# Re-spacing side work in a fused adaLN transformer block: gain flooring, down-weight Hadamard folds, first-block normalisation and residual loads

A Trainium2 kernel in raw Bass, reviewed for correctness before it was run.

## The reference

~~~python
import numpy as np
import jax
import jax.numpy as jnp
def _softmax(x, axis=-1):
    return jax.nn.softmax(x, axis=axis)
def _gelu(x):
    return jax.nn.gelu(x, approximate=True)
def _silu(x):
    return jax.nn.silu(x)
def _sigmoid(x):
    return jax.nn.sigmoid(x)
def _layernorm(x, axis=-1, eps=1e-05):
    m = jnp.mean(x, axis=axis, keepdims=True)
    v = jnp.var(x, axis=axis, keepdims=True)
    return (x - m) / jnp.sqrt(v + eps)
def _scatter_add(tgt, idx, src, axis=0):
    return tgt.at[idx].add(src)
def _segment_sum(src, seg, n):
    return jax.ops.segment_sum(src, seg, n)
kernel_name = 'mk_adaln_d1_jaxref_r4_11f3d8'
def setup_inputs(seed: int=0):
    np.random.seed(seed)
    _w = jnp.asarray
    def _L0_attn_setup():
        import jax, jax.numpy as jnp
        import numpy as np
        H = 16
        D_MODEL = 512
        HEAD_DIM = D_MODEL // H
        B, S = (4, 512)
        key = jax.random.key(seed)
        ks = jax.random.split(key, 9)
        std = D_MODEL ** (-0.5)
        hidden_states = jax.random.normal(ks[0], (B, S, D_MODEL), dtype=jnp.float32)
        q_w = jax.random.normal(ks[1], (H * HEAD_DIM, D_MODEL), dtype=jnp.float32) * std
        k_w = jax.random.normal(ks[2], (HEAD_DIM, D_MODEL), dtype=jnp.float32) * std
        v_w = jax.random.normal(ks[3], (HEAD_DIM, D_MODEL), dtype=jnp.float32) * std
        o_w = jax.random.normal(ks[4], (D_MODEL, H * HEAD_DIM), dtype=jnp.float32) * std
        q_b = jnp.zeros((H * HEAD_DIM,), dtype=jnp.float32)
        k_b = jnp.zeros((HEAD_DIM,), dtype=jnp.float32)
        v_b = jnp.zeros((HEAD_DIM,), dtype=jnp.float32)
        o_b = jnp.zeros((D_MODEL,), dtype=jnp.float32)
        return {'hidden_states': hidden_states, 'q_w': q_w, 'q_b': q_b, 'k_w': k_w, 'k_b': k_b, 'v_w': v_w, 'v_b': v_b, 'o_w': o_w, 'o_b': o_b}
    _L0_attn_in = _L0_attn_setup()
    def _L0_ffn_setup():
        import jax, jax.numpy as jnp
        import numpy as np
        HIDDEN = 512
        INTER = 2048
        SCALE = 64.0
        def fwht(x):
            orig_shape = x.shape
            n = orig_shape[-1]
            x = x.reshape(-1, n)
            h = 1
            while h < n:
                x = x.reshape(-1, n // (2 * h), 2, h)
                a, b = (x[:, :, 0, :], x[:, :, 1, :])
                x = jnp.stack([a + b, a - b], axis=2).reshape(-1, n)
                h *= 2
            return (x / jnp.sqrt(jnp.asarray(n, x.dtype))).reshape(orig_shape)
        key = jax.random.key(seed)
        ks = jax.random.split(key, 8)
        inp = jax.random.normal(ks[0], (4, 512, HIDDEN), dtype=jnp.float32)
        SU_ug = jnp.where(jax.random.bernoulli(ks[1], 0.5, (HIDDEN,)), 1.0, -1.0).astype(jnp.float32)
        SU_dp = jnp.where(jax.random.bernoulli(ks[2], 0.5, (INTER,)), 1.0, -1.0).astype(jnp.float32)
        Wscale_ug = jax.random.uniform(ks[3], (2 * INTER,), jnp.float32, 0.5, 1.5)
        Wscale_dp = jax.random.uniform(ks[4], (HIDDEN,), jnp.float32, 0.5, 1.5)
        W_up = jax.random.normal(ks[5], (INTER, HIDDEN), dtype=jnp.float32) * 0.02
        W_gate = jax.random.normal(ks[6], (INTER, HIDDEN), dtype=jnp.float32) * 0.02
        W_down = jax.random.normal(ks[7], (HIDDEN, INTER), dtype=jnp.float32) * 0.02
        return {'input': inp, 'SU_ug': SU_ug, 'SU_dp': SU_dp, 'Wscale_ug': Wscale_ug, 'Wscale_dp': Wscale_dp, 'W_up': W_up, 'W_gate': W_gate, 'W_down': W_down}
    _L0_ffn_in = _L0_ffn_setup()
    _L0_c = _w((lambda *s: np.random.randn(*s).astype(np.float32) * 0.05)(4, 512))
    _L0_wmod = _w((lambda *s: np.random.randn(*s).astype(np.float32) * 0.05)(512, 6 * 512) * 512 ** (-0.5))
    _d = {'L0_attn_hidden_states': _L0_attn_in['hidden_states'], 'L0_attn_q_w': _L0_attn_in['q_w'], 'L0_attn_q_b': _L0_attn_in['q_b'], 'L0_attn_k_w': _L0_attn_in['k_w'], 'L0_attn_k_b': _L0_attn_in['k_b'], 'L0_attn_v_w': _L0_attn_in['v_w'], 'L0_attn_v_b': _L0_attn_in['v_b'], 'L0_attn_o_w': _L0_attn_in['o_w'], 'L0_attn_o_b': _L0_attn_in['o_b'], 'L0_ffn_SU_ug': _L0_ffn_in['SU_ug'], 'L0_ffn_SU_dp': _L0_ffn_in['SU_dp'], 'L0_ffn_Wscale_ug': _L0_ffn_in['Wscale_ug'], 'L0_ffn_Wscale_dp': _L0_ffn_in['Wscale_dp'], 'L0_ffn_W_up': _L0_ffn_in['W_up'], 'L0_ffn_W_gate': _L0_ffn_in['W_gate'], 'L0_ffn_W_down': _L0_ffn_in['W_down'], 'L0_c': _L0_c, 'L0_wmod': _L0_wmod}
    _x0 = _d['L0_attn_hidden_states']
    _d['L0_attn_hidden_states'] = jax.random.normal(jax.random.fold_in(jax.random.key(seed), 1), (4, 1024, 512), dtype=_x0.dtype)
    del _x0
    return _d
def reference(L0_attn_hidden_states, L0_attn_q_w, L0_attn_q_b, L0_attn_k_w, L0_attn_k_b, L0_attn_v_w, L0_attn_v_b, L0_attn_o_w, L0_attn_o_b, L0_ffn_SU_ug, L0_ffn_SU_dp, L0_ffn_Wscale_ug, L0_ffn_Wscale_dp, L0_ffn_W_up, L0_ffn_W_gate, L0_ffn_W_down, L0_c, L0_wmod):
    def _L0_attn_ref(hidden_states, q_w, q_b, k_w, k_b, v_w, v_b, o_w, o_b):
        import jax, jax.numpy as jnp
        import numpy as np
        H = 16
        D_MODEL = 512
        HEAD_DIM = D_MODEL // H
        B, S = (4, 512)
        b, s, _ = hidden_states.shape
        q = (hidden_states @ q_w.T + q_b).reshape(b, s, H, HEAD_DIM)
        k = hidden_states @ k_w.T + k_b
        v = hidden_states @ v_w.T + v_b
        scores = jnp.einsum('bqhd,bkd->bhqk', q, k) / HEAD_DIM ** 0.5
        causal = jnp.triu(jnp.ones((s, s), dtype=bool), k=1)
        scores = jnp.where(causal[None, None], -jnp.inf, scores)
        attn = jax.nn.softmax(scores.astype(jnp.float32), axis=-1).astype(q.dtype)
        out = jnp.einsum('bhqk,bkd->bqhd', attn, v).reshape(b, s, H * HEAD_DIM)
        return out @ o_w.T + o_b
    def _L0_ffn_ref(input, SU_ug, SU_dp, Wscale_ug, Wscale_dp, W_up, W_gate, W_down):
        import jax, jax.numpy as jnp
        import numpy as np
        HIDDEN = 512
        INTER = 2048
        SCALE = 64.0
        def fwht(x):
            orig_shape = x.shape
            n = orig_shape[-1]
            x = x.reshape(-1, n)
            h = 1
            while h < n:
                x = x.reshape(-1, n // (2 * h), 2, h)
                a, b = (x[:, :, 0, :], x[:, :, 1, :])
                x = jnp.stack([a + b, a - b], axis=2).reshape(-1, n)
                h *= 2
            return (x / jnp.sqrt(jnp.asarray(n, x.dtype))).reshape(orig_shape)
        n = SU_ug.shape[0]
        x = input.reshape(-1, n)
        x = fwht(x * SU_ug) / SCALE
        x_up = x @ W_up.T * (Wscale_ug[:INTER] * SCALE)
        x_gate = x @ W_gate.T * (Wscale_ug[INTER:] * SCALE)
        x = jax.nn.silu(x_gate) * x_up
        x = fwht(x * SU_dp) / SCALE
        x = x @ W_down.T * (Wscale_dp * SCALE)
        return x.reshape(input.shape)
    x = L0_attn_hidden_states
    mod = (_silu(L0_c) @ L0_wmod).reshape(L0_c.shape[0], 6, 1, -1)
    sa, ca, ga, sb, cb, gb = (mod[:, 0], mod[:, 1], mod[:, 2], mod[:, 3], mod[:, 4], mod[:, 5])
    ga = (2 * (ga >= 0) - 1) * jnp.maximum(jnp.abs(ga), 0.25)
    gb = (2 * (gb >= 0) - 1) * jnp.maximum(jnp.abs(gb), 0.25)
    h = _layernorm(x, axis=-1) * (1 + ca) + sa
    x = x + ga * _L0_attn_ref(h, L0_attn_q_w, L0_attn_q_b, L0_attn_k_w, L0_attn_k_b, L0_attn_v_w, L0_attn_v_b, L0_attn_o_w, L0_attn_o_b)
    h = _layernorm(x, axis=-1) * (1 + cb) + sb
    x = x + gb * _L0_ffn_ref(h, L0_ffn_SU_ug, L0_ffn_SU_dp, L0_ffn_Wscale_ug, L0_ffn_Wscale_dp, L0_ffn_W_up, L0_ffn_W_gate, L0_ffn_W_down)
    return x
_drawn_inputs = setup_inputs
def setup_inputs(seed=0):
    import zlib
    import numpy as np
    out = dict(_drawn_inputs(seed))
    spreads = {'L0_attn_q_b': (0.0, 0.8),
     'L0_attn_k_b': (0.0, 0.8),
     'L0_attn_v_b': (0.0, 0.343),
     'L0_attn_o_b': (0.0, 0.312)}
    factors = {'L0_ffn_Wscale_ug': 5.083, 'L0_ffn_Wscale_dp': 7.478}
    for name, (base, spread) in spreads.items():
        noise = np.random.default_rng([zlib.crc32(name.encode()), seed]).standard_normal(out[name].shape)
        drawn = base * np.exp(spread * noise) if base else spread * noise
        out[name] = jnp.asarray(drawn.astype(out[name].dtype))
    for name, factor in factors.items():
        out[name] = (out[name] * factor).astype(out[name].dtype)
    return out
~~~

## The kernel before

This version passed the check below.

Parts that the change does not touch are left out, as marked.

~~~python
import concourse.bass as bass
from concourse import mybir
from contextlib import ExitStack
F32 = mybir.dt.float32
F32R = mybir.dt.float32r
ALU = mybir.AluOpType
ACT = mybir.ActivationFunctionType
AX = mybir.AxisListType
P = 128
D = 512
KT = D // P
HEADS = 16
HD = D // HEADS
GROUPS = KT
FF = 2048
FT = FF // P
HALF = 512
SCALE = HD ** -0.5
EPS = 1e-5
BIG = 2.0 ** 100
UNITS = [
    [(0, 0, 512, 0)], [(1, 128, 384, 0), (3, 384, 128, 384)], [(2, 256, 256, 0), (6, 768, 256, 256)],
    [(0, 512, 512, 0)], [(1, 512, 512, 0)], [(2, 512, 512, 0)],
    [(3, 512, 512, 0)], [(4, 512, 512, 0)], [(5, 640, 384, 0), (7, 896, 128, 384)],
]
NU = len(UNITS)
PART_ENDS, PARTS_OF_HEAD = (4, 8), 2
TRIANGLES = {u: [col for kt, q0, _, col in parts if q0 == kt * P]
             for u, parts in enumerate(UNITS) if any(q0 == kt * P for kt, q0, _, _ in parts)}
BLOCKS_AT = {(kt, q0 // P + n): (u, col + n * P) for u, parts in enumerate(UNITS) for kt, q0, w, col in parts for n in range(w // P)}
PAIRS, FIRST_UNITS = 4, 3
SUMMED_UNITS = (4, 5, 6, 7)
PR_SLOTS = 2 * FIRST_UNITS + (NU - FIRST_UNITS) + 2
FIRST_PART_UNITS = 6
WEIGHED = [
    [(0, 0, (0, 4)), (1, 0, (1, 5)), (2, 0, (2, 6)), (3, 0, (3, 7)), (0, "sum", ((0, 3), (6, 7))), (1, "sum", ((0, 2), (6, 6))),
     (2, 1, (2, 6)), (3, 1, (3, 7)), (0, "sum", ((1, 3),)), (1, 1, (1, 5)), (2, 2, (2, 6)), (3, 2, (3, 7)), (0, 1, (4,)), (0, 2, (4,)),
     (1, 2, (5,)), (2, 6, (6,)), (3, 6, (7,))],
    [(0, 3, (4,)), (1, 3, (5,)), (2, 3, (6,)), (3, 3, (3, 7)), (0, 4, (4,)), (1, 4, (5,)), (2, 4, (6,)), (0, "sum", ((3, 3), (5, 7))),
     (1, 5, (5,)), (2, 5, (6,)), (3, 4, (7,)), (1, "sum", ((1, 2), (5, 6))), (2, "sum", ((0, 1), (5, 5))), (3, 5, (7,)),
     (0, "sum", ((2, 3), (7, 7))), (3, 7, (7,)), (1, "sum", ((2, 2), ("all", 6))), (2, "sum", ((1, 1), ("all", 5))),
     (3, "sum", ((0, 0), ("all", 4))), (0, "sum", (("all", 7),))],
]
SLOTS = [
    [(3, 0, 512, 0)], [(4, 0, 512, 0)], [(5, 0, 512, 0)], [(6, 0, 512, 0)], [(7, 0, 512, 0)], [(7, 512, 512, 0)],
    [(6, 512, 384, 0), (0, 0, 128, 384)], [(2, 0, 384, 0), (4, 512, 128, 384)], [(5, 512, 256, 0), (1, 0, 256, 256)],
]
NS = len(SLOTS)
FIRST_PART = {qt: i for i, parts in enumerate(SLOTS) for qt, k0, _, _ in parts if qt >= 4 and k0 == 0}
AHEAD = 2
STATS = {(1, 4): 0, (1, 8): 1, (2, 4): 2, (2, 8): 3, (3, 4): 4, (3, 8): 5, (4, 4): 6, (4, 8): 7}
ROOT_STEP = 5
NORM_ROWS = {(6, 1): 0, (6, 4): 1, (6, 7): 2, (7, 1): 3, (7, 4): 4, (7, 7): 5, (8, 2): 6, (8, 6): 7}
OUT_TILES = {5: {2: 0, 6: 1}, 6: {2: 2, 6: 3}, 7: {2: 4, 6: 5}, 8: {2: 6, 6: 7}}
BIAS_STEP, BIAS_UNIT = 4, 7
ROWS = {(9, 4): (0, 0), (9, 8): (0, 1), (10, 4): (0, 2), (10, 8): (0, 3), (11, 4): (1, 0), (11, 8): (1, 1), (12, 4): (1, 2), (12, 8): (1, 3)}
KV_STEP = 13
TOP_UNIT, FIRST_WEIGHED = 2, 6
STACK_UNITS = (3, 7)
FIRST_PARTS, LATER_PARTS = (0, 1), (2, 5, 3, 4)
PART_ROWS = 32
PART_BANKS = (2, 7)
BESIDE_MAXIMA = {("max", 0, 2 * k + 1): k for k in range(KT)}
FIRST_TOP_UNIT = 6
SHIFTS_STEP, SHIFTS_UNIT = 1, 4
FLOOR_STEP, FLOORS = 6, 5
PROJECTION_STEPS = (1, 5)
FOLDS = [("across", left, u) for left, us in ((18, (4, 8)), (17, (4, 8)), (16, (4, 8)), (15, (2, 4, 6, 8)), (14, (4, 8)), (13, (4, 8)), (12, (4, 8))) for u in us]
FOLDS += [("along", left, u) for left, us in ((10, (4, 8)), (9, (4, 8)), (8, (4, 8)), (7, (2, 4, 6, 8)), (6, (4, 8)), (5, (4, 8)), (4, (4, 8))) for u in us]
FOLD_RING = 4
BLOCK_IN, STAT_LEFT, NORM_LEFT, CROSS_LEFT, CAST_LEFT = 7, 6, 5, 2, 1
TURNS, HADS = [(4, 6), (3, 4), (3, 6), (3, 8)], [(1, 1), (1, 3), (1, 5), (1, 7)]
X_STEP, STATS_STEP, DEV_STEP, NORM_STEP, CROSS_STEP, HI_STEP = 1, 4, 5, 5, 8, 10
TURN_STEPS, HAD_STEPS = {6: (0, 1), 7: (2, 3)}, {11: (0, 1), 12: (2, 3)}
TAIL_TILES = {3: 0, 4: 1, 5: 2, 8: 3, 9: 4, 10: 5, 13: 6, 14: 7}
NT = HALF // P
UG_RING, D_RING = 3, 4
STORE_AFTER, LOAD_BEFORE, FIRST_LOADS = 1, 1, 4
PLAIN = 2
FIRST_HALVES = PLAIN * FT
ITEMS, TOKENS = 7, HALF // 2
UP_FIRST, UP_SECOND, UP_LAST, BOTH, SECONDS, ALL_GATE, GATE_FIRST = 0, 1, 3, 5, 4, 6, 2
BOTH_BANK, GATES_BANK = 2, 3
ADDED, BOTH_ADDED, GATES_ADDED, PART_ADDED, FIRST_ADDED, FIRST_MULTIPLIED = 5, 1, 2, 3, 4, 5
HALVES_RING = 3
INPUT_STEPS = {13: (0, 1, 3), 14: (4, 5, 6), 15: (2,)}
INPUT_SUMS = {2: 0, 4: 1, 5: 2, 6: 3}
SUMS_MADE = {4: 1, 5: 2, 6: 3, 2: 4}
def probs_slot(H, u):
    return H % 2 * FIRST_UNITS + u if u < FIRST_UNITS else FIRST_UNITS + u
def output_place(t):
    return (PAIRS - 1 - t % PAIRS) * 2 + t // PAIRS
def feature(g):
    return (g - 2) % FT if g >= FIRST_HALVES else g % FT
def side_work(H, heads):
    b, n = divmod(H, HEADS)
    left = heads - H
    begin, units, ends = [], [[] for _ in range(NU)], [[] for _ in range(NU)]
    if n % 4 == 1 and H + 3 < heads:
        begin = [("q", (H + 3) // 4, h) for h in range(2)]
    if 0 < H < heads - 1:
        units[TOP_UNIT].append(("top", H + 1))
    if 0 < H < heads - AHEAD:
        for i in range(NS):
            units[i].append(("max", H + AHEAD, i))
    if H == 0:
        for place, key in enumerate([("max", 1, i) for i in range(NS)] + [("max", 2, i) for i in range(NS)]):
            units[place // 2].append(key)
        units[FIRST_TOP_UNIT].append(("top", 1))
    if H == SHIFTS_STEP:
        units[SHIFTS_UNIT].append(("shifts",))
    if b:
        for u, t in OUT_TILES.get(n, {}).items():
            units[u].insert(0, ("out", b - 1, t))
    if H - n + HEADS < heads:
        for u in range(NU):
            if (n, u) in ROWS:
                ends[u].append(("rows", b + 1, *ROWS[n, u]))
        if n == KV_STEP:
            units[2].insert(0, ("kv", b + 1, 0))
            units[5].insert(0, ("kv", b + 1, 1))
            units[8].append(("v", b + 1))
    for kind in ("across", "along"):
        for i, (_, at, u) in enumerate(f for f in FOLDS if f[0] == kind):
            if at == left:
                ends[u].append((kind, i))
    for kind, where in (("turn", TURNS), ("had", HADS)):
        for k, (at, u) in enumerate(where):
            if at == left:
                ends[u].append((kind, k))
    return begin, units, ends
def side_before():
    order = [("rows", 0, 0, k) for k in range(KT)] + [("rows", 0, 1, 0), ("rows", 0, 1, 1), ("q", 0, 0)]
    order += [("rows", 0, 1, 2), ("rows", 0, 1, 3), ("kv", 0, 0), ("q", 0, 1), ("kv", 0, 1)]
    return order + [("max", 0, i) for i in range(NS)] + [("top", 0), ("v", 0)]
def side_places(B):
    order = side_before()
    for H in range(B * HEADS):
        begin, units, ends = side_work(H, B * HEADS)
        order += begin + [key for u in range(NU) for key in units[u] + ends[u]]
    return {key: place for place, key in enumerate(order)}
class Chain:
    def __init__(self, engine, sem):
        self.engine, self.sem, self.base, self.n = engine, sem, 0, 0
# ... lines 145 to 148 left out
def program(nc, io, B, S):
    TT = S // P
    assert S == 2 * HALF and TT == 8 and B > 1
    x1_dram = nc.dram_tensor("x1_dram", (B, TT, P, D), F32).ap()
    gains_dram = nc.dram_tensor("gains_dram", (2, B, D), F32).ap()
    inverse_dram = nc.dram_tensor("inverse_sums_dram", (4, S), F32).ap()
    qw_dram = nc.dram_tensor("qw_split_dram", (GROUPS, P, 2, KT, P), F32).ap()
    across_dram = nc.dram_tensor("down_across_dram", (FF, D), F32).ap()
    down_dram = nc.dram_tensor("down_split_dram", (FF, 2, D), F32).ap()
    items_dram = nc.dram_tensor("upgate_items_dram", (FT, P, 2, ITEMS, 2 * P), F32).ap()
    dram = dict(x1=x1_dram, gains=gains_dram, inverse=inverse_dram, qw=qw_dram, across=across_dram, down=down_dram, items=items_dram)
    ctx = ExitStack()
    with ctx:
        def sem(name):
            return ctx.enter_context(nc.semaphore(name))
        def place(stack, name, shape, dt=F32):
            return stack.enter_context(nc.sbuf_tensor(name, shape, dt))
        banks = ctx.enter_context(nc.psum_tensor("banks", [P, 8, HALF], F32))
        K = dict(
# ... lines 168 to 171 left out
        with ExitStack() as s:
            A = dict(
# ... lines 174 to 180 left out
                x1xr=place(s, "x1_and_residual", [P, 4, D]), ga=place(s, "gain_row", [P, D]),
                ob=place(s, "output_bias", [P, D]), across=place(s, "across", [P, P]),
                kvb=place(s, "kvb", [P, 1]), qb=place(s, "qb_group", [P, 1]),
                m1=place(s, "max_all", [P, 8]), nm=place(s, "neg_max", [P, 2 * 8], F32R), mr=place(s, "neg_max_rows", [16, 2, P], F32R),
# ... lines 185 to 187 left out
        with ExitStack() as s:
            place(s, "under_fold", [P, 2 * KT * S])
            W = dict(fold=place(s, "fold_split", [P, 2, 2, D], F32R))
            with ExitStack() as first:
                W["raw"] = place(first, "fold_raw", [P, FOLD_RING, D])
            W["again"] = place(s, "fold_again", [P, FOLD_RING, D])
            W["across"] = A["across"]
        with ExitStack() as s:
            place(s, "under_q_split", [P, 2 * KT * S + TT * D + 2 * KT * P + S + 2 * S + 2 * KT * P + 2 * HALF + HALF])
            Z = dict(q_split=place(s, "q_weights_split", [P, 2, KT, D], F32R))
# ... lines 198 to 204 left out
        with ExitStack() as s:
            F = dict(
# ... lines 207 to 220 left out
        with ExitStack() as s:
            place(s, "under_items", [P, 2 * NT * D + 2 * KT * HALF + 2 * KT * HALF + KT * HALF])
            N = dict(wq=[place(s, f"items_ring{n}", [P, 2, ITEMS, 2 * P], F32R) for n in range(2)])
# ... lines 224 to 256 left out
def phase(nc, io, dram, B, S, sem, banks, K, A, W, Z, F, N):
    TT = S // P
    ALL = B * HEADS
    BLOCKS = B * S // HALF
    STEPS = BLOCKS * FT
    x1_dram, gains_dram, inverse_dram, qw_dram = dram["x1"], dram["gains"], dram["inverse"], dram["qw"]
    across_rows, down_rows, items_dram = dram["across"], dram["down"], dram["items"]
    ident, had, mod, eps, scratch, su, sug = (K[n] for n in ("ident", "had", "mod", "eps", "scratch", "su", "sug"))
    T = dict(x=A["x"], st6=A["st6"], mv=A["mv"], rs=A["rs"], x_in=[sem(f"x_in{t}") for t in range(TT)],
             stats_ready=sem("stats_ready"), sd_ready=sem("sd_ready"), rs_ready=sem("rs_ready"), xn_ready=sem("xn_ready"), first_xn=sem("first_xn"))
    SLOTS_SCORE, SLOTS_SIDE = 3, 4
# ... lines 268 to 273 left out
    x1, xr = x1xr[:, 0:2, :], x1xr[:, 2:4, :]
    raw, fold, again, across = W["raw"], W["fold"], W["again"], W["across"]
    fx1, xn, hs, hb, fht = F["x1"], F["xn"], F["hs"], F["hb"], F["ht"]
    ugr, wr, dr, sg, y, ys, gbw, out_sb = (F[n] for n in ("ugr", "wr", "dr", "sg", "y", "ys", "gbw", "out_sb"))
# ... lines 278 to 359 left out
    with nc.Block() as block:
        @block.sync
        def _(sp):
# ... lines 363 to 423 left out
                if g - UG_RING >= FIRST_HALVES - FT:
                    sp.wait_ge(items_lo, g - UG_RING - (FIRST_HALVES - FT) + 1)
                    sp.wait_ge(weights_summed, g - UG_RING - (FIRST_HALVES - FT) + 1)
                sp.dma_start(ugr[g % UG_RING][:], io["w_ug"][g % FT]).then_inc(ug_in[g % UG_RING], 16)
            def load_items(n):
                if n == 2:
                    sp.wait_ge(ug_done, FIRST_HALVES)
                    for half in range(2):
                        sp.wait_ge(items_out[half], 16 * (FT // 2 - 1))
                if n == HALVES_RING + 1:
                    sp.wait_ge(items_out[0], 16 * FT // 2)
                    sp.wait_ge(products_made, ITEMS)
                if n == FT:
                    sp.wait_ge(items_out[1], 16 * FT // 2)
                if n >= HALVES_RING + 2:
                    sp.wait_ge(products_made, ITEMS * (n - HALVES_RING + 1))
                r = (n - 2) % HALVES_RING
                sp.dma_start(wq[r][:].bitcast(F32), items_dram[feature(FIRST_HALVES + n)]).then_inc(items_in[r], 16)
            def load_down(g):
                if g == 0:
                    sp.wait_ge(scored, ALL * NU)
                    for n in range(2):
                        sp.wait_ge(fold_out[n], 16 * FT)
                if g >= D_RING:
                    sp.wait_ge(d_done, g - D_RING + 1)
                sp.dma_start(dr[g % D_RING][:].bitcast(F32), down_rows[feature(g) * P:(feature(g) + 1) * P]).then_inc(d_in[g % D_RING], 16)
            def store_block(blk):
                b, h = divmod(blk, 2)
                for t in range(NT):
                    sp.wait_ge(out_ready, blk * NT + t + 1)
                    sp.dma_start(io["out"][b, h * NT + t], out_sb[:, t, :]).then_inc(stored, 16)
            def network(g):
                blk, f = divmod(g, FT)
                if g + UG_RING < FIRST_HALVES:
                    load_upgate(g + UG_RING)
                if 2 <= g + 2 < STEPS and g:
                    load_down(g + 2)
                if FIRST_HALVES + 2 <= g + HALVES_RING < STEPS:
                    load_items(g + HALVES_RING - FIRST_HALVES)
                if f == X_STEP:
                    if blk:
                        store_block(blk - 1)
                    if blk + 1 < BLOCKS:
                        load_block(blk + 1)
                if blk == 0 and f in TAIL_TILES:
                    store_tile(B - 1, TAIL_TILES[f])
                if g == FT - 1:
                    sp.wait_ge(x1_ready, B * TT)
                    sp.dma_start(gbw[:], gains_dram[1:2].to_broadcast([P, B, D])).then_inc(gbw_in, 16)
            def step(H):
                b, n = divmod(H, HEADS)
                begin, _, _ = side_work(H, ALL)
                if H > 4 and H % 4 == 1:
                    spread_inverses(H // 4 - 1)
                for key in begin:
                    side_taken(sp, key)
                if H + 3 < ALL:
                    load_stack(H + 3)
                if H + 1 < ALL:
                    load_max(H + 1)
                if begin and begin[0][1] + 1 < ALL // 4:
                    fetch_group(begin[0][1] + 1)
                if ALL - H == BLOCK_IN:
                    load_block(0)
                if H:
                    gather(H - 1)
                if H == FLOOR_STEP + 1:
                    sp.wait_ge(gains_ready, 1)
                    for gain in range(2):
                        sp.dma_start(gains_dram[gain], gains[gain * PART_ROWS:gain * PART_ROWS + B]).then_inc(gains_out, 16)
                if b and n == 2:
                    load_gains(b - 1)
                    load_residual(b - 1, 0)
                    load_residual(b - 1, 1)
                if b:
                    for t in OUT_TILES.get(n, {}).values():
                        store_tile(b - 1, t)
                if b == 0 and n < TT // 2 and B > 1:
                    for t in (2 * n, 2 * n + 1):
                        load_rows(1, t)
                if n >= KV_STEP and b + 2 < B:
                    for t in range(3 * (n - KV_STEP), min(TT, 3 * (n - KV_STEP) + 3)):
                        load_rows(b + 2, t)
                left = ALL - H
                if left == BLOCK_IN:
                    load_upgate(0)
                if left == AHEAD + 1:
                    for i in range(NS - SLOTS_SIDE, NS):
                        side_taken(sp, ("max", ALL - 1, i))
                    load_upgate(1)
            def begin():
                wmv = io["wmod"].rearrange("(k p) (m n) -> m p k n", p=P, n=D)
                wmk = io["wmod"].rearrange("(k p) (m n) -> k p m n", p=P, n=D)
                def load_part(m):
                    sp.dma_start(wm[m], wmv[m]).then_inc(wm_in[m], 16)
                sp.dma_start(ct, io["cT"]).then_inc(c_in, 16)
                for t in range(TT // 2):
                    sp.dma_start(x[:, t, :], io["x"][0, t]).then_inc(x_in[t], 16)
                for k in range(KT):
                    for m in FIRST_PARTS:
                        sp.dma_start(wm[m][:, k, :], wmk[k, :, m, :]).then_inc(wm_first_in[k], 16)
                for t in range(TT // 2, TT):
                    sp.dma_start(x[:, t, :], io["x"][0, t]).then_inc(x_in[t], 16)
                sp.dma_start(q_raw, io["qwT"].rearrange("(k p) n -> p k n", p=P)).then_inc(qw_raw_in, 16)
                for r in range(3):
                    sp.dma_start(kv_raw[:, :, r * HD:(r + 1) * HD], io["kwT"].rearrange("(k p) n -> p k n", p=P)).then_inc(kvw_in, 16)
                sp.dma_start(kv_raw[:, :, 96:P], io["vwT"].rearrange("(k p) n -> p k n", p=P)).then_inc(kvw_in, 16)
                sp.dma_start(qb[:], io["qb"][0]).then_inc(qw_in, 16)
                load_part(2)
                for r in range(3):
                    sp.dma_start(kvb[r * HD:(r + 1) * HD, :], io["kb"]).then_inc(kvb_in, 16)
                sp.dma_start(kvb[96:P, :], io["vb"]).then_inc(kvb_in, 16)
                load_part(5)
                sp.wait_ge(part_done, 1)
                load_part(3)
                load_part(4)
                for h in range(2):
                    side_taken(sp, ("q", 0, h))
                for H in range(3):
                    load_stack(H)
                sp.wait_ge(qw_split_ready, KT)
                for G in range(GROUPS):
                    sp.dma_start(qw_dram[G], q_split[:, :, :, G * P:(G + 1) * P].bitcast(F32)).then_inc(qw_out, 16)
                load_max(0)
                for to, of in ((had_raw, io["had"]), (su[:, 0:KT], io["su_ug"]), (su[:, KT:], io["su_dp"]), (sug[:], io["ws_ug"]),
                               (wsd, io["ws_dp"].to_broadcast([B, D]))):
                    sp.dma_start(to, of).then_inc(small_in, 16)
                sp.dma_start(ow_raw[:], io["owT"].rearrange("(k p) n -> p k n", p=P)).then_inc(ow_in, 16)
                sp.wait_ge(qw_out, 16 * GROUPS)
                fetch_group(1)
            begin()
            for H in range(ALL):
                step(H)
            gather(ALL - 1)
            sp.wait_ge(pv_done, ALL * PARTS_OF_HEAD)
            load_down(0)
            load_upgate(2)
            spread_inverses(ALL // 4 - 1)
            load_down(1)
            load_down(2)
            load_gains(B - 1)
            for t in range(2):
                load_residual(B - 1, t)
            for n in range(2):
                sp.wait_ge(gathered[n], 80 * ALL // 2)
# ... lines 569 to 575 left out
        def _(act):
# ... lines 577 to 609 left out
            def load_fold(kind, i):
                if kind == "across":
                    if i == 0:
                        act.dma_start(across[:], io["across"]).then_inc(across_in, 16)
                    act.dma_start(raw[:, i % FOLD_RING, :], io["w_down"].rearrange("(q j) n -> j q n", j=FT)[i]).then_inc(fold_in[i % FOLD_RING], 16)
                else:
# ... lines 616 to 619 left out
            def store_fold(key):
                kind, i = key
                side_taken(act, key)
                if kind == "across":
                    act.dma_start(across_rows.rearrange("(q j) n -> j q n", j=FT)[i], fold[:, i % 2, 0, :].bitcast(F32)).then_inc(fold_out[i % 2], 16)
                else:
                    act.dma_start(down_rows[i * P:(i + 1) * P], fold[:, i % 2].bitcast(F32)).then_inc(fold_out[i % 2], 16)
            def fold_halves(key):
                kind, i = key
                use = (FT if kind == "along" else 0) + i
                r = side_filled(act, key)
                if i + FOLD_RING < FT:
                    load_fold(kind, i + FOLD_RING)
                if use >= 2:
                    act.wait_ge(fold_out[i % 2], 16 * (use // 2))
                if kind == "across":
                    nc.scalar.activation(fold[:, i % 2, 0, :].bitcast(F32), side[:, r, :], ACT.Copy).then_inc(side_free[r], 1)
                else:
                    nc.scalar.activation(fold[:, i % 2, 0, :], side[:, r, :], ACT.Copy, scale=su[:, KT + i:KT + i + 1]).then_inc(fold_hi, 1)
            def fold_transfers(H, u):
                for kind in ("across", "along"):
                    for i, (_, left, at) in enumerate(f for f in FOLDS if f[0] == kind):
                        if (ALL - left) * NU + at + STORE_AFTER == H * NU + u:
                            store_fold((kind, i))
                        if kind == "across" and i < FOLD_RING and (ALL - H, u) == (FOLDS[0][1] + 1, FIRST_LOADS + i):
                            load_fold(kind, i)
                        if kind == "along" and i == 0 and (ALL - left) * NU == H * NU + u + LOAD_BEFORE:
                            for first in range(FOLD_RING):
                                load_fold(kind, first)
# ... lines 649 to 765 left out
            def side_step(keys):
                for key in keys:
                    if key[0] == "rows":
                        modulate(key)
                    elif key[0] in ("across", "along"):
                        fold_halves(key)
                    elif key[0] == "turn":
# ... lines 773 to 797 left out
            def step(H):
# ... lines 799 to 807 left out
                for u in range(NU):
# ... lines 809 to 827 left out
                    fold_transfers(H, u)
                    left = ALL - H
                    if left == CROSS_LEFT and u == 6:
                        round_crossed(0, range(KT))
                    if (left, u) == (CAST_LEFT, 2):
                        cast_upgate(0)
            def copy_parts(n, rows):
# ... lines 835 to 945 left out
        def _(dve):
# ... lines 947 to 1032 left out
            def block_inverses(nb):
                dve.wait_ge(sd2_ready, nb + 1)
                chain.link(nc.vector.reciprocal(F["rs"][:, 1, :], F["rs"][:, 0, :]))
            def block_rows(nb, t):
                nc.vector.tensor_scalar(xn[:, t, :], fx1[nb % 2][:, t, :], F["mv"][:, t, 0:1], F["rs"][:, 1, t:t + 1],
                                        ALU.subtract, ALU.mult).then_inc(xn2_ready, 1)
# ... lines 1039 to 1167 left out
            def around(g):
# ... lines 1169 to 1173 left out
                if f == NORM_STEP:
                    block_inverses(nb)
                    for t in range(NT):
                        block_rows(nb, t)
                if f in (CROSS_STEP, CROSS_STEP + 1):
                    cross(nb, f - CROSS_STEP)
# ... lines 1180 to 1226 left out
                weighted(g)
                if 0 <= made < FT:
                    rest_of_sums(made)
                if g == 1:
                    for half in range(2):
                        scale_group(ALL // 4 - 1, half)
                if g in (0, 2):
                    for half in range(2):
                        split_group(ALL // 4 - 2 + g // 2, half)
                if f == 0 and blk:
                    outputs(blk - 1)
                if ahead:
                    around(g)
            def side_step(keys):
                for key in keys:
                    if key[0] == "rows":
                        split_rows(key)
                    elif key[0] == "q":
                        split_queries(key)
                    elif key[0] == "out":
                        project_tile(key)
                    elif key[0] == "along":
                        fold_rest(key)
                    elif key[0] == "shifts":
                        shifts(key)
                    elif key[0] == "had":
                        had_rest(0, key[1], side[:, slot(key)[0], :]).then_inc(side_free[slot(key)[0]], 1)
                    elif key[0] == "max":
                        reduce_slot(key)
                        if key[2] == NS - 1:
                            negate_maxima(key[1])
            def step(H):
                b, n = divmod(H, HEADS)
                begin, units, ends = side_work(H, ALL)
                G = H // 4 - 1
                if H % 4 == 1 and H > 4:
                    if begin and G:
                        for half in range(2):
                            scale_group(G - 1, half)
                    invert_sums(G)
                    if begin and G:
                        for half in range(2):
                            split_group(G - 1, half)
                if H in PROJECTION_STEPS:
                    for k in range(2):
                        projection_weights(2 * PROJECTION_STEPS.index(H) + k)
                side_step(begin)
                for u in range(NU):
                    side_step(units[u])
                    side_step(ends[u])
                    if u in PART_ENDS:
                        for key in (key for before in units[u - 4:u + 1] for key in before if key[0] == "out"):
                            project_rest(key)
                    if n == KV_STEP and b + 1 < B and u in STACK_UNITS:
                        stack_keys(b + 1, STACK_UNITS.index(u))
                    prepare(H, u)
                    if H % 4 == 1 and not begin and u == PART_ENDS[0]:
                        for half in range(2):
                            scale_group(G - 1, half)
                    if H % 4 == 1 and not begin and u == PART_ENDS[1]:
                        for half in range(2):
                            split_group(G - 1, half)
                    if b + 1 < B:
                        if (n, u) in STATS:
                            layer_norm_statistics(nc, dve, chain, T, b + 1, STATS[n, u])
                        if (n, u) == (ROOT_STEP, 2):
                            layer_norm_inverses(nc, dve, chain, T, b + 1)
                    left = ALL - H
                    if left == STAT_LEFT and 3 <= u < 3 + NT:
                        block_statistics(0, u - 3)
                    if (left, u) == (NORM_LEFT, 3):
                        block_inverses(0)
                    if left == NORM_LEFT and 4 <= u < 4 + NT:
                        block_rows(0, u - 4)
                    if left == CROSS_LEFT and u in (1, 4):
                        cross(0, u // 3)
                    if left == CROSS_LEFT and u in (7, 8):
                        crossed_rest(0, (2 * u - 14, 2 * u - 13))
                    if (left, u) == (CAST_LEFT, 4):
                        split_upgate(0)
            def split(hi, lo, raw):
                chain.link(nc.vector.tensor_copy(hi, raw))
                return nc.vector.tensor_tensor(lo, raw, hi.bitcast(F32), ALU.subtract)
            def shifts(key):
                r = side_filled(dve, key)
                for n in range(2):
                    last = nc.vector.scalar_tensor_tensor(out=mod[:, 2 + n], in0=side[:, r, n * KT * B:(n + 1) * KT * B].rearrange("p (k b) -> p k b", k=KT),
                                                          scalar=float(n), in1=su[:, 0:KT].unsqueeze(2).to_broadcast([P, KT, B]),
                                                          op0=ALU.add, op1=ALU.mult)
                last.then_inc(side_free[r], 1)
            def early():
                nc.vector.memset(cs, 0.0).then_inc(cs_clear, 1)
                nc.vector.memset(eps[:], EPS)
                nc.vector.memset(kst[96:98, :, :].bitcast(F32), 1.0)
                first_statistics(0, range(TT // 2))
                first_aggregates(0, first_stats)
                first_inverses(0, first_sd, first_rs)
                first_statistics(1, range(TT // 2, TT - 1))
                dve.wait_ge(shifts_done, 1)
                for n in range(2):
                    last = nc.vector.tensor_scalar(mod[:, n], shift_banks[:, n], float(n), None, ALU.add)
                last.then_inc(mod_ready, 1)
                first_statistics(1, [TT - 1])
                first_aggregates(1, T["stats_ready"])
            def first_statistics(h, tiles):
                for t in tiles:
                    dve.wait_ge(x_in[t], 16)
                    last = nc.vector.bn_stats(T["st6"][:, t, :], x[:, t, :])
                if t % (TT // 2) == TT // 2 - 1:
                    chain.link(last)
            def first_aggregates(h, done):
                for t in range(h * TT // 2, (h + 1) * TT // 2):
                    last = nc.vector.bn_aggr(T["mv"][:, t, :], T["st6"][:, t, :])
                last.then_inc(done, 1)
            def first_inverses(h, deviations, done):
                at = slice(h * TT // 2, (h + 1) * TT // 2)
                dve.wait_ge(deviations, 1)
                nc.vector.reciprocal(T["rs"][:, 1, at], T["rs"][:, 0, at]).then_inc(done, 1)
                dve.wait_ge(done, 1)
                for t in range(h * TT // 2, TT if h else 2):
                    nc.vector.tensor_scalar(x[:, t, :], x[:, t, :], T["mv"][:, t, 0:1], T["rs"][:, 1, t:t + 1],
                                            ALU.subtract, ALU.mult).then_inc(T["first_xn"], 1)
            def floor(stage):
                g = part_rows[1][both]
                if stage == 0:
                    dve.wait_ge(part_copied, 2)
                    dve.wait_ge(small_in, 80)
                    chain.link(nc.vector.tensor_scalar(signs, g, 0.0, 2.0, ALU.is_ge, ALU.mult))
                elif stage == 1:
                    chain.link(nc.vector.tensor_scalar(signs, signs, 1.0, None, ALU.subtract))
                elif stage == 2:
                    chain.link(nc.vector.scalar_tensor_tensor(out=sizes, in0=g, scalar=-1.0, in1=g, op0=ALU.mult, op1=ALU.max))
                elif stage == 3:
                    chain.link(nc.vector.scalar_tensor_tensor(out=gains, in0=sizes, scalar=0.25, in1=signs, op0=ALU.max, op1=ALU.mult))
                else:
                    last_rows = gains[PART_ROWS:PART_ROWS + B]
                    nc.vector.tensor_tensor(last_rows, last_rows, wsd, ALU.mult).then_inc(gains_ready, 1)
            def projection_weights(k):
                if k == 0:
                    dve.wait_ge(ow_in, 16)
                chain.link(nc.vector.tensor_copy(ow[:, 0, k, :], ow_raw[:, k, :]))
                nc.vector.tensor_tensor(ow[:, 1, k, :], ow_raw[:, k, :], ow[:, 0, k, :].bitcast(F32), ALU.subtract)
            def prepare(H, u):
                if (H, u) == (0, NU - 1):
                    dve.wait_ge(small_in, 80)
                    nc.vector.tensor_scalar(su[:, KT:], su[:, KT:], float(FF) ** -0.5, None, ALU.mult)
                    chain.link(nc.vector.tensor_scalar(su[:, 0:KT], su[:, 0:KT], float(D) ** -0.5, None, ALU.mult))
                    nc.vector.tensor_copy(had[:], had_raw).then_inc(had_ready, 1)
                if H == FLOOR_STEP and u < FLOORS:
                    floor(u)
            early()
# ... lines 1378 to 1394 left out
        def _(pe):
# ... lines 1396 to 1467 left out
            def fold_tile(key):
                kind, i = key
                if kind == "across":
                    pe.wait_ge(across_in, 16)
                    pe.wait_ge(fold_in[i % FOLD_RING], 16 * (i // FOLD_RING + 1))
                    r = side_slot(key)
                    last = nc.tensor.matmul(side[:, r, :], across[:], raw[:, i % FOLD_RING, :], start=True, stop=True)
                else:
                    pe.wait_ge(fold_in[i % FOLD_RING], 16 * ((FT + i) // FOLD_RING + 1))
# ... lines 1477 to 1603 left out
            def side_step(keys):
                for key in keys:
# ... lines 1606 to 1615 left out
                    elif key[0] == "top":
                        max_top(key)
                    elif key[0] in ("across", "along"):
                        fold_tile(key)
                    elif key[0] == "shifts":
# ... lines 1621 to 1734 left out
def kernel(**inputs):
# ... lines 1736 to 1740 left out
    B, S, _ = x.shape
# ... lines 1742 to 1745 left out
    arrays = dict(
# ... lines 1747 to 1755 left out
        w_down=lay(a["ffn_W_down"].T),
        had=hadamard(P), across=lay(np.kron(hadamard(FT), np.eye(P // FT, dtype=np.float32))),
    )
    nc = bacc.Bacc("TRN2", target_bir_lowering=False, num_devices=1)
    io = {k: nc.dram_tensor(f"in_{k}", v.shape, mybir.dt.from_np(v.dtype), kind="ExternalInput").ap() for k, v in arrays.items()}
    io["out"] = nc.dram_tensor("out", (B, S // P, P, D), F32, kind="ExternalOutput").ap()
# ... lines 1762 to 1765 left out
~~~

## The change

The change evens out the work that runs beside the attention heads. The 32 down-weight fold tiles go to a steady two per head step, starting a step earlier in each pass, instead of bunching four into one step. The gain floor moves from step 6 to step 13. The first feed-forward block's four normalisation tiles are spread over two steps, and the residual loads come one step later, so that no step has an overfull Vector or DMA queue.

~~~diff
--- before.py
+++ after.py
@@ -62,14 +62,15 @@
 PART_BANKS = (2, 7)
 BESIDE_MAXIMA = {("max", 0, 2 * k + 1): k for k in range(KT)}
 FIRST_TOP_UNIT = 6
 SHIFTS_STEP, SHIFTS_UNIT = 1, 4
-FLOOR_STEP, FLOORS = 6, 5
+FLOOR_STEP, FLOORS = 13, 5
 PROJECTION_STEPS = (1, 5)
-FOLDS = [("across", left, u) for left, us in ((18, (4, 8)), (17, (4, 8)), (16, (4, 8)), (15, (2, 4, 6, 8)), (14, (4, 8)), (13, (4, 8)), (12, (4, 8))) for u in us]
-FOLDS += [("along", left, u) for left, us in ((10, (4, 8)), (9, (4, 8)), (8, (4, 8)), (7, (2, 4, 6, 8)), (6, (4, 8)), (5, (4, 8)), (4, (4, 8))) for u in us]
+FOLDS = [("across", left, u) for left in range(19, 11, -1) for u in (4, 8)]
+FOLDS += [("along", left, u) for left in range(11, 3, -1) for u in (4, 8)]
 FOLD_RING = 4
 BLOCK_IN, STAT_LEFT, NORM_LEFT, CROSS_LEFT, CAST_LEFT = 7, 6, 5, 2, 1
+NORM_TILES = {(5, 4): 0, (5, 7): 1, (4, 1): 2, (4, 4): 3}
 TURNS, HADS = [(4, 6), (3, 4), (3, 6), (3, 8)], [(1, 1), (1, 3), (1, 5), (1, 7)]
 X_STEP, STATS_STEP, DEV_STEP, NORM_STEP, CROSS_STEP, HI_STEP = 1, 4, 5, 5, 8, 10
 TURN_STEPS, HAD_STEPS = {6: (0, 1), 7: (2, 3)}, {11: (0, 1), 12: (2, 3)}
 TAIL_TILES = {3: 0, 4: 1, 5: 2, 8: 3, 9: 4, 10: 5, 13: 6, 14: 7}
@@ -492,8 +493,9 @@
                     for gain in range(2):
                         sp.dma_start(gains_dram[gain], gains[gain * PART_ROWS:gain * PART_ROWS + B]).then_inc(gains_out, 16)
                 if b and n == 2:
                     load_gains(b - 1)
+                if b and n == 3:
                     load_residual(b - 1, 0)
                     load_residual(b - 1, 1)
                 if b:
                     for t in OUT_TILES.get(n, {}).values():
@@ -1295,10 +1297,10 @@
                     if left == STAT_LEFT and 3 <= u < 3 + NT:
                         block_statistics(0, u - 3)
                     if (left, u) == (NORM_LEFT, 3):
                         block_inverses(0)
-                    if left == NORM_LEFT and 4 <= u < 4 + NT:
-                        block_rows(0, u - 4)
+                    if (left, u) in NORM_TILES:
+                        block_rows(0, NORM_TILES[left, u])
                     if left == CROSS_LEFT and u in (1, 4):
                         cross(0, u // 3)
                     if left == CROSS_LEFT and u in (7, 8):
                         crossed_rest(0, (2 * u - 14, 2 * u - 13))
~~~

## The check

The check is the build for the chip, then a run in the instruction-level simulator with its race detector on. The run must end, and the outputs must be finite and agree with the reference within bounds. The ways it can end:

A. it passes
B. a data race: two accesses to the same memory (SBUF, PSUM or DRAM) that nothing orders, a PSUM bank conflict among them
C. a semaphore race: a wait that different increments can meet, or an increment or clear that is not ordered with a wait and can change what the wait sees
D. deadlock or hang: instructions wait on each other for ever, whether the build finds the cycle, the simulator stops, or the run times out
E. NaN or inf turns up in an output or on the way
F. wrong values: finite, but they differ from the reference by more than the check allows
G. a read of memory that was never written or still holds another tile's data, or an access out of bounds
H. the build refuses the kernel: no space, an operand or instruction that the hardware rules do not allow, or a check of the builder such as low-precision accumulation
I. the chip stops the program with an error

## The review, before the run

Sizes: B=4, HEADS=16, so ALL=64, NU=9 and `left = 64 - H`.

**Fold counts.** `range(19, 11, -1)` and `range(11, 3, -1)` with units (4, 8) give 16 entries each, so both passes still cover FT=16 tiles. PE, ACT and DVE all take their order from `side_work`, so the side-ring order stays consistent.

**First across loads (least trusted).**
- `fold_transfers` issues them at `(ALL - H, u) == (FOLDS[0][1] + 1, FIRST_LOADS + i)`. That was left 19, H=45. It is now left 20, H=44, units 4 to 7.
- The across branch of `load_fold` has no wait: it goes straight to `act.dma_start(raw[:, i % FOLD_RING, :], ...)`. Its safety is purely positional.
- What lies under `raw`? `under_fold` skips 2·KT·S = 8192 columns. The skip for `q_weights_split` begins `2 * KT * S + TT * D`, so attention storage evidently starts with the split activations and then `x`, which is [P, 8, 512] = 4096 columns.
- `fold_split` (2048) plus `fold_raw` (2048) cover exactly that region. So `fold` lies on `x[:, 0:4]` and `raw[:, i]` on `x[:, 4+i]`.
- When does `x` die? H=44 is b=2, n=12. `H - n + HEADS` = 48 < 64, so rows work for batch 3 is still scheduled. `ROWS` has `(12, 4): (1, 2)` and `(12, 8): (1, 3)`.
- Those are the last transposes of second-half tokens, which come from tiles 4 to 7 of `x`. The last runs in `ends[8]` of H=44.
- ACT therefore starts overwriting tile 4 at unit 4 and tile 7 at unit 7, while PE must still read all four for `("rows", 3, 1, 3)` at unit 8.
- At unit 4 ACT can have waited for rows (1, 2), but nothing visible waits for (1, 3). Several `max` side tiles come between them and the side ring has four slots, so PE cannot be assumed that far ahead.
- In the old schedule the loads came at H=45. ACT had by then passed `modulate` for (1, 3), whose side-slot wait proves that PE had read `x`. The new schedule loses that order. The result is a DMA write against a PE read in SBUF.

**Across to along.** The last across tile is H=52 unit 8. Its store is one unit later, at H=53 unit 0. The along loads start at H=52 unit 8, after ACT's wait for the last across result. `again` shares `raw`'s bytes, but the last across read is finished by then. The DRAM read-back needs the `fold_out` wait in lines not shown; the old version needed the same wait.

**`fold` over x[:, 0:4].** The first write is at H=45 unit 4. Rows (3, 0, k) ended at n=10. Safe.

**Gain floor.** DVE runs the five stages at H=13 units 0 to 4. SP waits `gains_ready` at H=14, and `load_gains(0)` is at H=18. The counts agree and there is no cycle. The remaining doubt is whether `part_rows`, `signs` or `wsd` share bytes that are reused between steps 6 and 13; their placement is not shown.

**NORM_TILES.** `block_inverses(0)` at (5, 3) precedes all four tiles. The last tile is at (4, 4), before the first turn at (4, 6). There are still four `xn2_ready` increments. Moving these writes later cannot expose an older user of `xn`.

**Residual loads.** They move from n=2 to n=3, while the first output tile is at n=5. The number of loads is unchanged.

**Numerics, shapes and build.** No arithmetic, dtype, allocation or operand shape changes.

The early loads could also corrupt the last transposed rows, but the race detector should report the unordered overlap first.

Chances: A 7%, B 84%, C 1%, D 2%, E 1%, F 3%, G 1%, H 1%, I 0%.

Forecast: B

## The result

The version failed with a data race.

~~~text
RaceCondition: Single-core race (core 0)
READ(x) without proper synchronization with prior op WRITE(fold_raw) that updates fold_in0 to 16, but this READ only waited on fold_in0 >= 0. The prior op is SDMA packets on HWDGE queue of Activation (qActDynamicHW) engines 0,1,2,3,4,5,6,7,8,9,10,11,12,13,14,15 (#1 on engine 0).
Prior Instruction I-3955 : ACT DMACopy out=[dt.float32@fold_raw_set:[[2048, 128], [1, 512]]] in=[dt.float32@in_w_down_set:[[8192, 128], [1, 512]]] queue=qActDynamicHW mode=Copy oob_is_err=True cce_op=AluOpType.bypass single_packet=False ant_dge_precooked=True  update:S[fold_in0]+=16
Current Instruction I-19416 :  PE Matmult wait:S[side_free2]>=137 out=[dt.float32@banks_set+2560:[[4096, 128], [1, 128]]] in=[dt.float32@ident_set:[[128, 128], [1, 128]], dt.float32@x_set+2432:[[4096, 128], [1, 128]]] start_tensor_calc=True stop_tensor_calc=True is_transpose=True tile_size=(128, 128) tile_position=(0, 0) 
~~~

## The repair

A later version passed the same check. Against the failing version:

~~~diff
--- before.py
+++ after.py
@@ -59,20 +59,20 @@
 STACK_UNITS = (3, 7)
 FIRST_PARTS, LATER_PARTS = (0, 1), (2, 5, 3, 4)
 PART_ROWS = 32
 PART_BANKS = (2, 7)
 BESIDE_MAXIMA = {("max", 0, 2 * k + 1): k for k in range(KT)}
 FIRST_TOP_UNIT = 6
 SHIFTS_STEP, SHIFTS_UNIT = 1, 4
 FLOOR_STEP, FLOORS = 13, 5
 PROJECTION_STEPS = (1, 5)
-FOLDS = [("across", left, u) for left in range(19, 11, -1) for u in (4, 8)]
-FOLDS += [("along", left, u) for left in range(11, 3, -1) for u in (4, 8)]
+FOLDS = [("across", left, u) for left, us in ((18, (4, 8)), (17, (4, 8)), (16, (4, 8)), (15, (4, 8)), (14, (2, 5, 8)), (13, (2, 5, 8)), (12, (4, 8))) for u in us]
+FOLDS += [("along", left, u) for left, us in ((10, (4, 8)), (9, (4, 8)), (8, (4, 8)), (7, (4, 8)), (6, (2, 4, 6, 8)), (5, (4, 8)), (4, (4, 8))) for u in us]
 FOLD_RING = 4
 BLOCK_IN, STAT_LEFT, NORM_LEFT, CROSS_LEFT, CAST_LEFT = 7, 6, 5, 2, 1
 NORM_TILES = {(5, 4): 0, (5, 7): 1, (4, 1): 2, (4, 4): 3}
 TURNS, HADS = [(4, 6), (3, 4), (3, 6), (3, 8)], [(1, 1), (1, 3), (1, 5), (1, 7)]
 X_STEP, STATS_STEP, DEV_STEP, NORM_STEP, CROSS_STEP, HI_STEP = 1, 4, 5, 5, 8, 10
 TURN_STEPS, HAD_STEPS = {6: (0, 1), 7: (2, 3)}, {11: (0, 1), 12: (2, 3)}
 TAIL_TILES = {3: 0, 4: 1, 5: 2, 8: 3, 9: 4, 10: 5, 13: 6, 14: 7}
 NT = HALF // P
 UG_RING, D_RING = 3, 4
~~~

## Why

**The two accesses.** The tool sets `WRITE(fold_raw)`, an ACT `DMACopy` that fills slot 0 and counts on `fold_in0`, against `READ(x)`, a PE transpose at `x_set+2432`. `x` has a row of 4096 columns, in eight tiles of 512. 2432 = 4·512 + 384, so the read is tile 4, columns 384 to 511. That is feature chunk k=3 of the second half of the tokens.

**Why they share bytes.** `place(s, "under_fold", [P, 2 * KT * S])` skips 8192 columns, and `fold_split` then `fold_raw` take 2048 each. The review inferred that `x` begins at the same 8192. In that layout `fold_raw` slot 0 lies on tile 4 of `x`, and the tool's overlap agrees with this.

**Which trip.** B is 4, so `ALL` is 64. The first across loads are issued by `(ALL - H, u) == (FOLDS[0][1] + 1, FIRST_LOADS + i)`.
- Before the change `FOLDS[0][1]` was 18, so the loads fell at left 19, H=45, units 4 to 7.
- After it the value is 19, so they fall at left 20, H=44, units 4 to 7.
- H=44 is b=2, n=12. There `ROWS` still holds `(12, 8): (1, 3)`, which is `("rows", 3, 1, 3)` in `ends[8]`. This is the last read of tiles 4 to 7, and its chunk is k=3, as the offset says.
- The same chunk of batch 2 was read at H=28, far behind ACT by then.

**Why nothing orders them.** The across branch of `load_fold` holds only `act.dma_start(...)`, with no wait before it. ACT issues slot 0 at unit 4, ahead of its own work for that rows key, which stands in `ends[8]`, so it has not yet waited for the transpose. PE has no reason to wait on `fold_in0` before a read of `x`, hence "only waited on fold_in0 >= 0".

**What the repair does.** The across list starts again at left 18, so the loads return to H=45. ACT has then passed `modulate` for `("rows", 3, 1, 3)`. Its wait for the filled side slot stands behind PE's finished read, though the body of `modulate` is left out. As far as the printed code shows, that wait orders the overlap, and the later version passes the same check. The order is still positional: `load_fold` has gained no wait, and another shift to an earlier step could bring the race back.

**What is not involved.** The choice of units within each step only spreads the 16 across and 16 along tiles; both lists still count 16. `FLOOR_STEP`, `NORM_TILES` and the later `load_residual` stay as they were in the failing version, and the repaired version passes with them.

**Not settled.** The repair also moves the along pass back from left 11 to left 10. The failing run stopped at the first race, so whether an along start at left 11 is safe is not run. Whether slots 1 to 3 would have raced too is also not shown, though their tiles are read by the same late rows key.

## On a chip

Yes, it could do harm: the Trainium skill's architecture overview says the engines are independent and that unsynchronised access to the same memory is a real hazard. If the copy lands before the transpose, rows of `w_down` replace the last feature chunk of the tokens in tile 4 of batch 3, and the output is wrong. Whether the timing on a chip would bring this about is not shown.

## The review in hindsight

The review was right on the letter, the place and the mechanism. Three steps decided it: noticing that the across branch of `load_fold` has no wait, adding up the skipped columns to put `fold_raw` on tiles 4 to 7 of `x`, and turning `FOLDS[0][1] + 1` into H=44, where `(12, 8): (1, 3)` is still to come. The tool's offset 2432, which is tile 4 and chunk 3, and slot 0 on `fold_in0` match that count exactly.

The place of `x` rested on an inference from the `under_q_split` sum, and the review said "evidently". The result bears it out. Its remark that ACT may already have waited for rows (1, 2) also fits, since the first report is on chunk 3. No flaw of weight shows in the part on the first across loads.

## What to carry to other kernels

When a schedule constant moves, look for everything else computed from it. Here the first entry of a list of compute tiles also set the time of unguarded loads. For a buffer laid over older storage, find the last reader of the old tenant and ask which wait of the issuing engine proves that reader done. If that wait belongs to other work and comes first only by its place in the program, count the steps with real numbers again after each shift; place in the program without such a wait proves nothing about another engine. Making the late reader wait for the overwriting copy would be no cure, because it would then read the new bytes.
